# A change to a kernel

A Trainium2 kernel in raw Bass. Each change is traced through the code before it is run; then its result is given, and at the end why.

## The kernel

This version passes the check below. Parts that the changes do not touch are left out, as marked.

~~~python
from contextlib import ExitStack
import concourse.bass as bass
from concourse import mybir
P = 128
D = 64
ALU = mybir.AluOpType
ACT = mybir.ActivationFunctionType
F32 = mybir.dt.float32
F16 = mybir.dt.float16
BF16 = mybir.dt.bfloat16
I32 = mybir.dt.int32
AX_X = mybir.AxisListType.X
EPS = 1e-5
SLOPE = 0.2
# ... lines 15 to 17 left out
INV_SQRT2 = 0.7071067811865476
X_BOUND = float(D) ** 0.5
def gnn_stack(nc, x, adj, w_gat0, w_gat0_t, a_gat0, w0, b0, wa, ba, wh_t, bh, wo_t, bo, gamma, beta,
              w_gat3, w_gat3_t, a_gat3, out):
    B, N, _ = x.shape
    T = N // P
    H = bh.shape[0]
    HALF = N // 2
    TD = T * D
# ... lines 27 to 32 stand in the diff
        def ps(name, shape, dt=F32):
            return ctx.enter_context(nc.psum_tensor(name, shape, dt))
        def sem(name):
            return ctx.enter_context(nc.semaphore(name))
        X = sb("X", [P, B * TD])
        mask_t = sb("mask_t", [P, T, N], BF16)
# ... lines 39 to 45 stand in the diff
        wh = sb("wh", [P, H, D])
        wo = sb("wo", [P, 2, D])
# ... lines 48 to 51 left out
        wa_bc = sb("wa_bc", [P, D])
        ba_bc = sb("ba_bc", [P, D])
        w0_c = sb("w0_c", [P, 1])
        b0_c = sb("b0_c", [P, 1])
        rng_z = sb("rng_z", [P, 2])
        rng_abs = sb("rng_abs", [P, 2])
        rng_log = sb("rng_log", [P, 2])
        pair_lift = sb("pair_lift", [P, 1])
        shift_bc = sb("shift_bc", [P, D])
        ln_sum = sb("ln_sum", [P, T])
        ln_mean = sb("ln_mean", [P, T])
# ... lines 63 to 68 stand in the diff
        h_t = sb("h_t", [P, 2, HALF])
        V = sb("V", [P, 3, T, D + 2])
        ring = sb("ring", [P, NW, N])
        accs = sb("accs", [P, T, D + 1])
        recip = sb("recip", [P, T])
        o = sb("o", [P, TD])
# ... lines 75 to 80 left out
        below = sb("below", [P, TD])
        z_t = sb("z_t", [P, 2, N])
# ... lines 83 to 89 left out
        EV_both = sb("EV_both", [P, 4 * TD])
        EV = EV_both[:, 0:2 * TD].rearrange("p (t n) -> p t n", t=T)
        EV_rest = EV_both[:, 2 * TD:4 * TD].rearrange("p (t n) -> p t n", t=T)
        parts = sb("parts", [P, 2, 3, T, 2 * D], BF16)
        FA = sb("FA", [P, 2, 2, N], F16)
        hi = sb("hi", [P, 2, HALF], F16)
        lo = sb("lo", [P, 2, HALF], F16)
        sq = sb("sq", [P, TD])
# ... lines 98 to 101 left out
        z = EV_both[:, :].rearrange("p (t n) -> p t n", t=T)
        z2, on_xc, leaky, on_y = relu_z, sp_log, score, zt
        on_sum = sb("on_sum", [P, T])
        on_mean = sb("on_mean", [P, T])
# ... lines 106 to 112 stand in the diff
        AX_both = ps("AX", [P, 2, HALF])
        AX = [AX_both[:, k, :] for k in range(2)]
        def tiles(ap):
            return ap.rearrange("p (t d) -> p t d", t=T)
        def x_of(b):
            return tiles(X[:, bass.ds(b * TD, TD)])
        def cols(ap):
            return ap.unsqueeze(2).broadcast_to([P, T, D])
        def chans(ap):
            return ap.unsqueeze(1).broadcast_to([P, T, D])
        def acc_of(t):
            return ACC[:, t // 4, (t % 4) * (D + 1):(t % 4 + 1) * (D + 1)]
        acc_all = ACC[:, :, 0:4 * (D + 1)].rearrange("p a (t n) -> p a t n", t=4)
# ... lines 126 to 132 stand in the diff
            (w_gat_t[:, 0, :], w_gat0_t), (w_gat_t[:, 1, :], w_gat3_t),
            (a_gat[:, 0, :], a_gat0), (a_gat[:, 1, :], a_gat3),
            (wh[0:D, :, :], wh_t), (wh[D:P, :, :], wh_t), (wo[:, :, :], wo_t.rearrange("(c k) d -> k c d", c=2)),
            (bh_bc[:, :, :], bh.partition_broadcast(P)), (bo_bc[:, :], bo.partition_broadcast(P)),
            (gamma_bc[:, :], gamma.partition_broadcast(P)), (beta_bc[:, :], beta.partition_broadcast(P)),
            (wa_bc[:, :], wa.partition_broadcast(P)), (ba_bc[:, :], ba.partition_broadcast(P)),
# ... lines 139 to 145 stand in the diff
        ident_zeroed = sem("ident_zeroed")
        consts_dve = sem("consts_dve")
        ident_made = sem("ident_made")
        consts_made = sem("consts_made")
        mask_row_made = sem("mask_row_made")
        mask_turned = sem("mask_turned")
        mask_copied = sem("mask_copied")
        self_copied = sem("self_copied")
        self_made = sem("self_made")
        wg_full = sem("wg_full")
# ... lines 156 to 161 stand in the diff
        ax_full = [sem("ax_full0"), sem("ax_full1")]
        ax_free = [sem("ax_free0"), sem("ax_free1")]
# ... lines 164 to 183 left out
        x_done = [sem(f"x_done{layer}") for layer in range(4)]
# ... lines 185 to 210 left out
        on_pool = sem("on_pool")
        def wait(eng, s, value):
            if not isinstance(value, int) or value > 0:
                eng.wait_ge(s, value)
        def exists(b):
            return 0 <= b < B
        TILE0 = {0: 0, 2: B * T, 3: B * T * (2 + H)}
# ... lines 218 to 223 stand in the diff
        for b in range(B):
            kinds = [("head", 0), ("head", 1)] + ([("out", None)] if b else []) + [("head", 2), ("head", 3)]
# ... lines 226 to 229 left out
        def is_head(u, h):
            return u is not None and u["kind"] == "head" and u["h"] == h
# ... lines 232 to 237 left out
        AX_AT = {}
# ... lines 239 to 280 left out
        for u in UNITS[:-1]:
# ... lines 282 to 285 left out
            if is_head(u, 0) and u["b"] > 0:
                place_pair("Z", u["b"] - 1, 2)
            if is_head(u, 2) and u["b"] + 1 < B:
                place_norm(2, u["b"] + 1)
            if is_head(u, 3):
                place_pair("Z", u["b"], 0)
        place_pair("Z", B - 1, 2)
        place_values(LAST)
# ... lines 294 to 299 stand in the diff
                if k == B - 2:
# ... lines 301 to 305 left out
        @block.sync
# ... lines 307 to 317 stand in the diff
                sp.wait_ge(hi_made, u["n"] + 1)
                for half in range(2):
                    cols_of = slice(half * HALF, (half + 1) * HALF)
                    own = slice(half * D, (half + 1) * D)
                    sp.dma_start(FA[0:D, par, 0, cols_of], hi[own, par, :]).then_inc(moved, 16)
                    sp.dma_start(FA[D:P, par, 1, cols_of], hi[own, par, :]).then_inc(moved, 16)
                sp.wait_ge(lo_made, u["n"] + 1)
                for half in range(2):
                    cols_of = slice(half * HALF, (half + 1) * HALF)
                    own = slice(half * D, (half + 1) * D)
                    sp.dma_start(FA[D:P, par, 0, cols_of], lo[own, par, :]).then_inc(moved, 16)
                    sp.dma_start(FA[0:D, par, 1, cols_of], lo[own, par, :]).then_inc(moved, 16)
            ov = out.rearrange("b (t p) d -> p b t d", p=P)
            for b in range(B):
                sp.wait_ge(x_done[3], b + 1)
                sp.dma_start(ov[:, b], Xv[:, b]).then_inc(out_written, 16)
            sp.wait_ge(out_written, 16 * B)
        @block.gpsimd
        def _(pool):
# ... lines 337 to 341 left out
            pool.tensor_copy(ident_bf[:, :], ident[:, :]).then_inc(ident_made, 1)
# ... lines 343 to 362 stand in the diff
                pool.tensor_tensor(y, by_half(tiles(ln_xc[:, :])), by_half(cols(ln_rstd[:, :])), ALU.mult)\
                    .then_inc(ln_pool, 1)
            def y_is_read(job):
                k, n = job
                pool.wait_ge(ax_full[k], n + 1)
            def add_diagonal(jt):
                blk = slice(jt * P, (jt + 1) * P)
                pool.wait_ge(mask_copied, T)
                pool.tensor_copy(mask_self_t[:, jt, :], mask_t[:, jt, :]).then_inc(self_copied, 1)
# ... lines 372 to 375 left out
            def gat_divide(layer, b):
                n = G0[layer] + b
                pool.wait_ge(gat_recip, n + 1)
                wait(pool, x_done[layer], b)
                pool.tensor_tensor(tiles(o[:, :]), accs[:, :, 1:D + 1], cols(recip[:, :]), ALU.mult).then_inc(gat_o, 1)
            def gat_add(layer, b):
                if layer == 0:
                    pool.wait_ge(elu_made, b + 1)
# ... lines 384 to 395 stand in the diff
                pool.wait_ge(gat_v_copied, n + 1)
# ... lines 397 to 417 stand in the diff
                        add_diagonal(cur - 2)
# ... lines 419 to 424 left out
            def channel_step(k, par):
                b = k + 4
                if exists(b):
                    wait(pool, ch_zt, b)
                    if b == 0:
                        y_is_read(AX_AT["T", 0, B - 1])
                    ln_scale(1, b)
                b = k + 2
                if exists(b):
                    pool.wait_ge(ch_feat, b + 1)
                    wait(pool, ch_e, b)
# ... lines 436 to 452 left out
            def out_center(n):
                pool.wait_ge(on_dve, 4 * n + 2)
                pool.tensor_tensor(tiles(on_xc[:, :]), tiles(z2[:, :]), cols(on_mean[:, :]), ALU.subtract)\
                    .then_inc(on_pool, 1)
                pool.wait_ge(on_pool, 6 * n + 1)
                pool.tensor_tensor(ln_sq[:, :], on_xc[:, :], on_xc[:, :], ALU.mult).then_inc(on_pool, 1)
            def values(u):
                own = V[:, u["n"] % 3, :, 1:D + 1]
                bias = bo_bc[:, :] if u["kind"] == "out" else bh_bc[:, u["h"], :]
                pool.wait_ge(v_copied, u["n"] + 1)
                pool.tensor_tensor(own, own, chans(bias), ALU.add).then_inc(v_made, 1)
            def divide(u):
                dst = tiles(z2[:, :]) if u["kind"] == "out" else z[:, :, u["h"] * D:(u["h"] + 1) * D]
                pool.wait_ge(z_epi, 3 * u["n"] + 2)
                pool.tensor_tensor(dst, tiles(leaky[:, :]), cols(recip[:, :]), ALU.mult).then_inc(z_epi, 1)
            def dot_unit(u):
# ... lines 469 to 473 left out
                if is_head(u, 3) and b > 0:
                    out_scale(b - 1)
                if is_head(u, 0) and b + 1 < B:
                    ln_center(2, b + 1)
# ... lines 478 to 485 stand in the diff
                divide(UNITS[LAST["n"] - 1])
                values(LAST)
                divide(LAST)
                out_center(B - 1)
# ... lines 490 to 496 stand in the diff
                pool.wait_ge(on_pool, 6 * n + 4)
                pool.tensor_tensor(tiles(on_y[:, :]), tiles(on_y[:, :]), chans(gamma_bc[:, :]), ALU.mult)\
                    .then_inc(on_pool, 1)
                pool.wait_ge(on_pool, 6 * n + 5)
                pool.tensor_tensor(tiles(on_y[:, :]), tiles(on_y[:, :]), chans(beta_bc[:, :]), ALU.add)\
                    .then_inc(on_pool, 1)
# ... lines 503 to 507 left out
        def _(act):
# ... lines 509 to 524 stand in the diff
                act.activation(h_t[:, b % 2, :], AX[k][:, :], ACT.Relu).then_inc(h_ready, 1)
                act.wait_ge(h_ready, H0[layer] + b + 1)
                act.sem_inc(ax_free[k], 1)
            def copy_acc(through=ACT.Copy):
                act.activation(accs_4d, acc_all, through).then_inc(acc_copied, 1)
            def gat_sums(layer, b):
# ... lines 531 to 533 left out
                wait(act, gat_o, G0[layer] + b)
                copy_acc(ACT.Relu if layer == 3 else ACT.Copy)
            def gat_below(b):
                act.wait_ge(gat_o, b + 1)
                act.activation(below[:, :], o[:, :], ACT.Relu, scale=-1.0).then_inc(elu_below, 1)
                act.wait_ge(elu_below, b + 1)
                act.activation(below[:, :], below[:, :], ACT.Exp, scale=-1.0).then_inc(elu_exp, 1)
            def gat_factors(layer, b):
                n, par, buf = G0[layer] + b, b % 2, gat_buf(b)
                for half in range(2):
                    k, at = AX_AT["GV", layer, b, half]
                    act.wait_ge(ax_full[k], at + 1)
                act.activation(halves_of(V[:, buf, :, 1:D + 1]), V_FULL, ACT.Copy).then_inc(gat_v_copied, 1)
# ... lines 547 to 550 left out
                act.activation(V[:, buf, :, 0], f2[:, par, :], ACT.Exp, bias=node_bias[:, par:par + 1], scale=SLOPE)\
                    .then_inc(node_made, 1)
                act.activation(pair_q[:, par, :], f2[:, par, :], ACT.Exp, bias=pair_bias[:, par:par + 1],
                               scale=1.0 - SLOPE).then_inc(pair_made, 1)
                act.wait_ge(f1_full, n + 1)
                act.activation(S[par][:, :], S[par][:, :], ACT.Relu, bias=f2_peak[:, par:par + 1])\
                    .then_inc(gain_clamped, 1)
# ... lines 558 to 568 stand in the diff
                    if cur + 1 < B:
# ... lines 570 to 580 left out
            def channel_step(k, par):
                b = k + 1
                if exists(b):
                    act.wait_ge(ch_ev, b + 1)
                    wait(act, ch_full, b - 1)
                    act.activation(parts[:, 1 - par, 0], EV[:, :, :], ACT.Copy).then_inc(ch_p1, 1)
                b = k + 3
                if exists(b):
                    act.wait_ge(ch_zt, b + 1)
                    act.activation(az[:, :], zt[:, :], ACT.Abs, bias=b0_c[:, :]).then_inc(ch_az, 1)
                    act.wait_ge(ch_az, b + 1)
                    act.activation(sp_log[:, :], az[:, :], ACT.Exp, scale=-1.0).then_inc(ch_exp, 1)
                    act.wait_ge(ch_exp, b + 1)
                    act.activation(sp_log[:, :], sp_log[:, :], ACT.Ln, bias=1.0).then_inc(ch_log, 1)
                b = k + 1
                if exists(b):
                    act.wait_ge(ch_r1, b + 1)
                    act.activation(parts[:, 1 - par, 1], EV_rest[:, :, :], ACT.Copy).then_inc(ch_p2, 1)
                b = k + 2
                if exists(b):
                    act.wait_ge(ch_score, b + 1)
                    wait(act, ch_r1, b)
                    act.activation(EV[:, :, D:2 * D], tiles(score[:, :]), ACT.Exp).then_inc(ch_e, 1)
# ... lines 604 to 618 left out
            def values(u):
# ... lines 620 to 624 left out
                act.activation(halves_of(V[:, u["n"] % 3, :, 1:D + 1]), V_FULL, ACT.Copy).then_inc(v_copied, 1)
# ... lines 626 to 629 left out
            def features(u):
# ... lines 631 to 634 left out
                act.activation(hi[:, buf_of(u), :], AX[k][:, :], ACT.Copy).then_inc(hi_made, 1)
# ... lines 636 to 677 left out
        @block.vector
# ... lines 679 to 720 stand in the diff
                dve.tensor_scalar(ln_ve[:, :], ln_var[:, :], 1.0 / D, EPS, ALU.mult, ALU.add).then_inc(ln_dve, 1)
            def gat_weights(layer, b, jt):
                m, par = TILE0[layer] + T * b + jt, b % 2
                if jt == 0:
                    dve.wait_ge(pair_made, G0[layer] + b + 1)
                    dve.wait_ge(gain_made, G0[layer] + b + 1)
                wait(dve, pv_done, m - NW + 1)
                dve.scalar_tensor_tensor(out=ring[:, jt, :], in0=S[par][:, :], scalar=pair_q[:, par, jt:jt + 1],
                                         in1=mask_t[:, jt, :], op0=ALU.max, op1=ALU.mult).then_inc(weight_done, 1)
            def node_max(layer, b):
                n, par = G0[layer] + b, b % 2
                for half in range(2):
                    k, at = AX_AT["GF", layer, b, half]
                    dve.wait_ge(ax_full[k], at + 1)
                wait(dve, pair_made, n - 1)
# ... lines 736 to 740 left out
                dve.tensor_reduce(f2_max[:, :], f2[:, par, :], AX_X, ALU.max).then_inc(f2_maxed, 1)
            def node_peak(layer, b):
# ... lines 743 to 745 left out
                dve.tensor_reduce(f2_peak[:, par:par + 1], AX[k][:, 0:P], AX_X, ALU.max).then_inc(f2_biased, 1)
                dve.wait_ge(f2_biased, 3 * n + 1)
                dve.sem_inc(ax_free[k], 1)
                dve.tensor_scalar(node_bias[:, par:par + 1], f2_peak[:, par:par + 1], -SLOPE, NODE_LIFT,
                                  ALU.mult, ALU.add).then_inc(f2_biased, 1)
                dve.tensor_scalar(pair_bias[:, par:par + 1], f2_peak[:, par:par + 1], SLOPE - 1.0, PAIR_LIFT,
                                  ALU.mult, ALU.add).then_inc(f2_biased, 1)
            def gat_reciprocal(layer, b):
                n = G0[layer] + b
                dve.wait_ge(acc_copied, UNIT0[layer] + b + 1)
                dve.reciprocal(recip[:, :], accs[:, :, 0]).then_inc(gat_recip, 1)
            def gat_elu(b):
                dve.wait_ge(elu_exp, b + 1)
# ... lines 759 to 783 stand in the diff
                            gat_elu(cur - 1)
# ... lines 785 to 790 left out
                    gat_elu(B - 1)
# ... lines 792 to 798 stand in the diff
                    dve.tensor_scalar(relu_z[:, :], zt[:, :], b0_c[:, :], 0.0, ALU.add, ALU.max).then_inc(ch_relu, 1)
                b = k + 4
                if exists(b):
                    ln_var_of(1, b)
                b = k + 1
                if exists(b):
                    dve.wait_ge(ch_p1, b + 1)
                    dve.tensor_tensor(EV_rest[:, :, :], EV[:, :, :], parts[:, 1 - par, 0], ALU.subtract)\
                        .then_inc(ch_r1, 1)
                b = k + 5
                if exists(b):
                    ln_mean_of(1, b)
                b = k + 3
                if exists(b):
                    dve.wait_ge(ch_log, b + 1)
                    dve.wait_ge(ch_relu, b + 1)
                    wait(dve, ch_ev, b - 1)
                    dve.tensor_tensor(feat[:, 1 - par, :], relu_z[:, :], sp_log[:, :], ALU.add).then_inc(ch_feat, 1)
# ... lines 817 to 822 left out
                if exists(b):
                    wait(dve, x_done[0], B)
                    sums = S[1 - par][:, :].rearrange("p (t n) -> p t n", t=T)
                    dve.wait_ge(ch_full, b + 1)
                    dve.reciprocal(tiles(ch_rden[:, :]), sums[:, :, D:2 * D]).then_inc(ch_recip, 1)
                    dve.wait_ge(ch_recip, b + 1)
                    dve.tensor_tensor(tiles(o[:, :]), sums[:, :, 0:D], tiles(ch_rden[:, :]), ALU.mult).then_inc(ch_o, 1)
                    dve.wait_ge(ch_o, b + 1)
                    dve.tensor_tensor(x_of(b), x_of(b), tiles(o[:, :]), ALU.add).then_inc(x_done[1], 1)
# ... lines 832 to 839 left out
            def epilogue(u):
                dve.wait_ge(acc_copied, UNIT0[2] + u["n"] + 1)
                dve.reciprocal(recip[:, :], accs[:, :, D]).then_inc(z_epi, 1)
                dve.scalar_tensor_tensor(out=tiles(leaky[:, :]), in0=accs[:, :, 0:D], scalar=SLOPE,
                                         in1=accs[:, :, 0:D], op0=ALU.mult, op1=ALU.max).then_inc(z_epi, 1)
            def feature_rest(u):
# ... lines 846 to 848 left out
                dve.tensor_tensor(lo[:, par, :], AX[k][:, :], hi[:, par, :], ALU.subtract).then_inc(lo_made, 1)
                dve.wait_ge(lo_made, u["n"] + 1)
                dve.sem_inc(ax_free[k], 1)
            def norms(u):
                n = 3 * u["n"]
                dve.wait_ge(sq_made, u["n"] + 1)
                dve.tensor_reduce(norm2[:, :], tiles(sq[:, :]), AX_X, ALU.add).then_inc(bound_dve, 1)
                dve.wait_ge(bound_dve, n + 1)
                dve.tensor_reduce(norm2_max[:, :], norm2[:, :], AX_X, ALU.max).then_inc(bound_dve, 1)
            def bias(u):
# ... lines 859 to 861 left out
                dve.tensor_reduce(norm2_all[:, :], AX[k][:, 0:P], AX_X, ALU.max).then_inc(ax_free[k], 1)
# ... lines 863 to 865 left out
            def out_mean(n):
                dve.wait_ge(z_epi, 3 * next(u["n"] for u in UNITS if u["kind"] == "out" and u["b"] == n) + 3)
                dve.tensor_reduce(on_sum[:, :], tiles(z2[:, :]), AX_X, ALU.add).then_inc(on_dve, 1)
                dve.wait_ge(on_dve, 4 * n + 1)
                dve.tensor_scalar(on_mean[:, :], on_sum[:, :], 1.0 / D, None, ALU.mult).then_inc(on_dve, 1)
            def out_var(n):
                dve.wait_ge(on_pool, 6 * n + 2)
                dve.tensor_reduce(on_var[:, :], tiles(ln_sq[:, :]), AX_X, ALU.add).then_inc(on_dve, 1)
                dve.wait_ge(on_dve, 4 * n + 3)
                dve.tensor_scalar(on_ve[:, :], on_var[:, :], 1.0 / D, EPS, ALU.mult, ALU.add).then_inc(on_dve, 1)
            def out_add(n):
                dve.wait_ge(on_pool, 6 * n + 6)
                dve.tensor_tensor(x_of(n), x_of(n), tiles(on_y[:, :]), ALU.add).then_inc(x_done[2], 1)
            def dot_unit(u, jt):
                b, nxt = u["b"], after(u)
                if jt == 0 and is_head(u, 3) and b > 0:
# ... lines 882 to 888 left out
                if jt == 4 and nxt:
                    bias(nxt)
                if jt == 6 and is_head(u, 0) and b + 1 < B:
# ... lines 892 to 899 stand in the diff
                norms(u)
                feature_rest(u)
            def dot_layer():
                bias(UNITS[0])
                for u in UNITS:
# ... lines 905 to 907 left out
                    if u["n"] + 2 == len(UNITS):
                        epilogue(u)
                        features(LAST)
                        bias(LAST)
# ... lines 912 to 922 left out
        def _(pe):
            pe.wait_ge(const_in, 16 * len(consts))
            for layer in range(2):
                for c in range(2):
                    last = pe.matmul(AX[0][c * CUT:(c + 1) * CUT, 2 * layer:2 * layer + 2], w_gat_t[:, layer, :],
# ... lines 928 to 949 stand in the diff
                last.then_inc(ax_full[k], 1)
            def node_tiles(b, t, half, c):
                return h_t[half * D:(half + 1) * D, b % 2, t * P + c * CUT:t * P + (c + 1) * CUT]
            def spread(k, column):
                for c in range(2):
                    last = pe.matmul(AX[k][c * CUT:(c + 1) * CUT, 0:P], column.broadcast_to([P, CUT]), ident[:, :],
                                     start=True, stop=True, skip_group_check=True)
                last.then_inc(ax_full[k], 1)
            def weigh(n, jt, values):
                pe.wait_ge(weight_done, n + 1)
                for t in range(T):
                    for c in range(2):
                        rows = slice(c * CUT, (c + 1) * CUT)
                        last = pe.matmul(acc_of(t)[rows, :], ring[:, jt, t * P + c * CUT:t * P + (c + 1) * CUT],
# ... lines 964 to 966 left out
            def gat_sums(layer, b, jt):
                n, buf = G0[layer] + b, gat_buf(b)
                if jt == 0:
                    pe.wait_ge(v_scaled, n + 1)
                    wait(pe, acc_copied, UNIT0[layer] + b)
# ... lines 972 to 985 left out
            def gat_nodes(layer, b):
# ... lines 987 to 999 left out
                elif layer == 3:
                    pe.wait_ge(exp_done, T * len(UNITS))
                for half in range(2):
                    own = slice(half * D, (half + 1) * D)
                    for c in range(2):
                        last = pe.matmul(S[par][c * CUT:(c + 1) * CUT, half * HALF:(half + 1) * HALF],
                                         w_gat[own, w, D:D + 1].broadcast_to([D, CUT]), h_t[own, par, :],
                                         start=True, stop=True, skip_group_check=True)
                last.then_inc(f1_full, 1)
            def spread_peak(layer, b):
# ... lines 1010 to 1023 stand in the diff
                        if jt == 0 and cur + 1 < B:
# ... lines 1025 to 1031 left out
            def channel_step(k, par):
# ... lines 1033 to 1037 left out
                wait(pe, x_done[1], k - 1)
# ... lines 1039 to 1045 left out
            def dots(m):
# ... lines 1047 to 1050 left out
                if m < 2:
                    pe.wait_ge(x_done[1], B - 1 + jt)
# ... lines 1053 to 1101 left out
            def features(u):
# ... lines 1103 to 1105 left out
                for i in chunks:
                    for half in range(2):
                        own = slice(half * D, (half + 1) * D)
# ... lines 1109 to 1181 left out
~~~

## The check

Each version is built for the chip and then run in the instruction-level simulator with its race detector on. The run must end, and the outputs must be finite and agree with the reference within bounds. A version can fail by a data race, a semaphore race, a deadlock, NaN or inf, wrong values, a read of memory that it has not written, or a refusal by the build. The simulator fills memory that was never written with NaN and refuses most reads of bytes that still belong to an earlier tile. The race detector takes semaphore waits and drains, with what follows from them, as order. Queue order serves between TensorE's matmuls and transposes, except in the row-tile case below; on another engine it does not order a compute instruction's write after an earlier compute instruction's read, whatever the distance. It also counts as data races, when nothing orders them, two engines on one PSUM bank and 32-partition quadrant, reads included; two matmuls from different row tiles of one tiling mode into one bank and quadrant; and two Pool instructions in which different Q7 cores both read or both write the same 16 partitions, the cores being counted from each operand's start partition. A wait on an engine's compute instruction covers its earlier compute instructions. Most reads of SBUF or PSUM bytes last written under another tensor's name are refused, padding included.

## Change 1, to the kernel above

~~~diff
--- before.py
+++ after.py
@@ -27,6 +27,7 @@
     NW = 8
     CUT = P // 2
     LAG = 3
+    EARLY = 4
     with ExitStack() as ctx:
         def sb(name, shape, dt=F32):
             return ctx.enter_context(nc.sbuf_tensor(name, shape, dt))
@@ -39,7 +40,7 @@
         mask_self_t = sb("mask_self_t", [P, T, N], BF16)
         ident = sb("ident", [P, P])
         ident_bf = sb("ident_bf", [P, P], BF16)
-        neg_half = sb("neg_half", [P, T])
+        neg_half = sb("neg_half", [P, EARLY * T])
         w_gat = sb("w_gat", [P, 2, D + 2])
         w_gat_t = sb("w_gat_t", [D, 2, D])
         a_gat = sb("a_gat", [D, 2, 2])
@@ -63,6 +64,10 @@
         ln_var = sb("ln_var", [P, T])
         ln_ve = sb("ln_ve", [P, T])
         ln_rstd = sb("ln_rstd", [P, T])
+        st_mean = sb("st_mean", [P, 2, B * T])
+        st_ve = sb("st_ve", [P, 2, B * T])
+        st_rstd = sb("st_rstd", [P, 2, B * T])
+        st_x = sb("st_x", [P, 2, TD])
         ln_xc = sb("ln_xc", [P, TD])
         ln_sq = sb("ln_sq", [P, TD])
         ln_y = sb("ln_y", [P, TD])
@@ -106,7 +111,7 @@
         on_var = sb("on_var", [P, T])
         on_ve = sb("on_ve", [P, T])
         on_rstd = sb("on_rstd", [P, T])
-        adj_rows = EV_both[:, 0:2 * N].bitcast(I32).rearrange("p (k n) -> p k n", k=2)
+        adj_rows = ring[:, :, :].bitcast(I32)
         mask_row = FA[:, 0, :, :].bitcast(BF16)
         S = [ps("S0", [P, N]), ps("S1", [P, N])]
         ACC = ps("ACC", [P, 2, HALF])
@@ -126,7 +131,7 @@
         V_FULL = AX_both[:, :, 0:T // 2 * D].rearrange("p h (t d) -> p h t d", t=T // 2)
         def halves_of(ap):
             return ap.rearrange("p (h t) d -> p h t d", h=2)
-        MT = [S[k][:, 0:N // 2].bitcast(BF16) for k in range(2)]
+        MT = [ACC[:, k, :].bitcast(BF16) for k in range(2)]
         consts = [
             (w_gat[0:D, 0, 0:D], w_gat0), (w_gat[D:P, 0, 0:D], w_gat0),
             (w_gat[0:D, 1, 0:D], w_gat3), (w_gat[D:P, 1, 0:D], w_gat3),
@@ -139,7 +144,7 @@
             (w0_c[:, :], w0.partition_broadcast(P)), (b0_c[:, :], b0.partition_broadcast(P)),
         ]
         accs_4d = accs[:, :, :].rearrange("p (a t) n -> p a t n", a=2)
-        x_in = sem("x_in")
+        x_in = [sem(f"x_in{b}") for b in range(B)]
         const_in = sem("const_in")
         adj_in = [sem(f"adj_in{t}") for t in range(T)]
         out_written = sem("out_written")
@@ -156,6 +161,11 @@
         wg_copied = sem("wg_copied")
         range_dve = sem("range_dve")
         range_act = sem("range_act")
+        st_mean_made = sem("st_mean_made")
+        st_squared = sem("st_squared")
+        st_var_made = sem("st_var_made")
+        st_rstd_made = sem("st_rstd_made")
+        y_made = sem("y_made")
         ln_dve = sem("ln_dve")
         ln_pool = sem("ln_pool")
         h_ready = sem("h_ready")
@@ -218,6 +228,10 @@
         UNIT0 = {0: 0, 2: B, 3: B * (2 + H)}
         H0 = {0: 0, 2: B, 3: 2 * B}
         G0 = {0: 0, 3: B}
+        def stat_of(ap, layer, b, count=1):
+            return ap[:, layer // 3, b * T:(b + count) * T]
+        def rstd_at(layer, b):
+            return max(b - EARLY + 2, 1) if layer == 0 else B - EARLY + 2 + b
         def gat_buf(b):
             return 2 * (b % 2)
         UNITS = []
@@ -294,6 +308,10 @@
         place_features(LAST)
         place_bound(LAST)
         place_gat(3)
+        def late_stats(layer, cur):
+            if layer == 0:
+                return cur + EARLY if cur + EARLY < B else None
+            return {1: B - 2, 3: B - 1}.get(cur)
         STEPS_BESIDE = {1: -5, 2: -4, 4: -3, 5: -2, 7: -1}
         def channel_layer(step, first_norm, first_unit):
             for k in range(B + 1):
@@ -307,11 +325,12 @@
         def _(sp):
             xv = x.rearrange("b (t p) d -> p b t d", p=P)
             Xv = X[:, :].rearrange("p (b t d) -> p b t d", b=B, t=T)
-            for b in range(B):
-                sp.dma_start(Xv[:, b], xv[:, b]).then_inc(x_in, 16)
+            for b in range(EARLY):
+                sp.dma_start(Xv[:, b], xv[:, b]).then_inc(x_in[b], 16)
             for t in range(T):
-                wait(sp, mask_row_made, t - 1)
-                sp.dma_start(adj_rows[:, t % 2, :], adj[t * P:(t + 1) * P, :]).then_inc(adj_in[t], 16)
+                sp.dma_start(adj_rows[:, t, :], adj[t * P:(t + 1) * P, :]).then_inc(adj_in[t], 16)
+            for b in range(EARLY, B):
+                sp.dma_start(Xv[:, b], xv[:, b]).then_inc(x_in[b], 16)
             for u in UNITS:
                 par = buf_of(u)
                 moved = features_in[par]
@@ -343,20 +362,51 @@
             pool.memset(neg_half[:, :], -0.5).then_inc(consts_made, 1)
             for k in range(3):
                 pool.memset(V[:, k, :, D + 1:D + 2], 1.0).then_inc(consts_made, 1)
-            pool.wait_ge(const_in, 16 * len(consts))
             pool.wait_ge(consts_made, 4)
-            pool.wait_ge(x_in, 16 * B)
+            def stat_center(layer, b):
+                n = G0[layer] + b
+                sx = st_x[:, n % 2, :]
+                wait(pool, st_var_made, 2 * n - 2)
+                pool.wait_ge(st_mean_made, 2 * n + 2)
+                pool.tensor_tensor(tiles(sx), x_of(b), cols(stat_of(st_mean, layer, b)), ALU.subtract)\
+                    .then_inc(st_squared, 1)
+                pool.wait_ge(st_squared, 2 * n + 1)
+                pool.tensor_tensor(sx, sx, sx, ALU.mult).then_inc(st_squared, 1)
+            def stat_rstd(layer, b, count=1):
+                pool.wait_ge(st_var_made, 2 * (G0[layer] + b + count))
+                pool.tensor_tensor(stat_of(st_rstd, layer, b, count), stat_of(st_ve, layer, b, count),
+                                   neg_half[:, 0:count * T], ALU.pow).then_inc(st_rstd_made, 1)
+            def gat_norm(layer, b):
+                n = G0[layer] + b
+                if layer == 0:
+                    pool.wait_ge(x_in[b], 16)
+                pool.wait_ge(st_rstd_made, rstd_at(layer, b))
+                wait(pool, y_made, 2 * n)
+                if layer == 3 and b == 0:
+                    pool.wait_ge(ln_pool, 4 * 2 * B)
+                pool.tensor_tensor(tiles(ln_xc[:, :]), x_of(b), cols(stat_of(st_mean, layer, b)), ALU.subtract)\
+                    .then_inc(y_made, 1)
+                if b > 0:
+                    y_is_read(AX_AT["T", layer, b - 1])
+                elif layer == 3:
+                    y_is_read(AX_AT["T", 2, B - 1])
+                pool.wait_ge(y_made, 2 * n + 1)
+                pool.tensor_tensor(ln_y[:, :].rearrange("p (q h d) -> p h q d", q=T // 2, h=2),
+                                   halves_of(tiles(ln_xc[:, :])), halves_of(cols(stat_of(st_rstd, layer, b))), ALU.mult)\
+                    .then_inc(y_made, 1)
             def ln_center(layer, b):
-                n = layer * B + b
+                n = (layer - 1) * B + b
                 wait(pool, ln_pool, 4 * n)
+                if n == 0:
+                    pool.wait_ge(y_made, 2 * B)
                 pool.wait_ge(ln_dve, 4 * n + 2)
                 pool.tensor_tensor(tiles(ln_xc[:, :]), x_of(b), cols(ln_mean[:, :]), ALU.subtract).then_inc(ln_pool, 1)
                 pool.wait_ge(ln_pool, 4 * n + 1)
                 pool.tensor_tensor(ln_sq[:, :], ln_xc[:, :], ln_xc[:, :], ALU.mult).then_inc(ln_pool, 1)
             def ln_scale(layer, b):
-                n = layer * B + b
+                n = (layer - 1) * B + b
                 pool.wait_ge(ln_dve, 4 * n + 4)
-                pool.tensor_tensor(ln_rstd[:, :], ln_ve[:, :], neg_half[:, :], ALU.pow).then_inc(ln_pool, 1)
+                pool.tensor_tensor(ln_rstd[:, :], ln_ve[:, :], neg_half[:, 0:T], ALU.pow).then_inc(ln_pool, 1)
                 pool.wait_ge(ln_pool, 4 * n + 3)
                 y = tiles(ln_y[:, :]) if layer == 1 else ln_y[:, :].rearrange("p (q h d) -> p h q d", q=T // 2, h=2)
                 by_half = (lambda ap: ap) if layer == 1 else halves_of
@@ -384,12 +434,6 @@
                 else:
                     pool.wait_ge(gat_o, B + b + 1)
                 pool.tensor_tensor(x_of(b), x_of(b), tiles(o[:, :]), ALU.add).then_inc(x_done[layer], 1)
-            def gat_scale(layer, b):
-                if b > 0:
-                    y_is_read(AX_AT["T", layer, b - 1])
-                elif layer == 3:
-                    y_is_read(AX_AT["T", 2, B - 1])
-                ln_scale(layer, b)
             def node_values(layer, b):
                 n, buf = G0[layer] + b, gat_buf(b)
                 own = V[:, buf, :, 1:D + 1]
@@ -397,21 +441,26 @@
                 pool.wait_ge(node_made, n + 1)
                 pool.tensor_tensor(own, own, cols(V[:, buf, :, 0]), ALU.mult).then_inc(v_scaled, 1)
             def gat_layer(layer):
-                for b in range(2):
-                    ln_center(layer, b)
-                    gat_scale(layer, b)
-                ln_center(layer, 2)
+                if layer == 0:
+                    for b in range(EARLY):
+                        stat_center(0, b)
+                    stat_rstd(0, 0, EARLY)
+                gat_norm(layer, 0)
+                gat_norm(layer, 1)
                 node_values(layer, 0)
-                gat_scale(layer, 2)
+                gat_norm(layer, 2)
                 for cur in range(B):
-                    if cur + 3 < B:
-                        ln_center(layer, cur + 3)
+                    late = late_stats(layer, cur)
+                    if late is not None:
+                        stat_center(layer, late)
                     if cur + 1 < B:
                         node_values(layer, cur + 1)
                     if cur > 0:
                         gat_divide(layer, cur - 1)
                     if cur + 3 < B:
-                        gat_scale(layer, cur + 3)
+                        gat_norm(layer, cur + 3)
+                    if late is not None:
+                        stat_rstd(layer, late)
                     if cur > 0 and (layer == 3 or cur < B - 1):
                         gat_add(layer, cur - 1)
                     if layer == 0 and 2 <= cur < 2 + T:
@@ -478,8 +527,12 @@
                 if is_head(u, 1) and b + 1 < B:
                     y_is_read(AX_AT["T", 2, b])
                     ln_scale(2, b + 1)
+                if is_head(u, 1) and b > 1:
+                    stat_center(3, b - 2)
                 if is_head(u, 2) and b > 0:
                     out_center(b - 1)
+                if is_head(u, 3) and b > 1:
+                    stat_rstd(3, b - 2)
             def dot_layer():
                 for u in UNITS[:-1]:
                     dot_unit(u)
@@ -490,7 +543,7 @@
                 out_scale(B - 1)
             def out_scale(n):
                 pool.wait_ge(on_dve, 4 * n + 4)
-                pool.tensor_tensor(on_rstd[:, :], on_ve[:, :], neg_half[:, :], ALU.pow).then_inc(on_pool, 1)
+                pool.tensor_tensor(on_rstd[:, :], on_ve[:, :], neg_half[:, 0:T], ALU.pow).then_inc(on_pool, 1)
                 pool.wait_ge(on_pool, 6 * n + 3)
                 pool.tensor_tensor(tiles(on_y[:, :]), tiles(on_xc[:, :]), cols(on_rstd[:, :]), ALU.mult)\
                     .then_inc(on_pool, 1)
@@ -509,16 +562,6 @@
             nc.scalar.preload_act_table_set("natural_log_exp_and_others")
             for dst, src in consts:
                 act.dma_start(dst, src).then_inc(const_in, 16)
-            for t in range(T):
-                act.wait_ge(mask_turned, t + 1)
-                act.activation(mask_t[:, :, t * P:(t + 1) * P], MT[t % 2][:, :].rearrange("p (j i) -> p j i", j=T),
-                               ACT.Copy).then_inc(mask_copied, 1)
-            act.wait_ge(range_dve, 2)
-            act.activation(rng_abs[:, :], rng_z[:, :], ACT.Abs, bias=b0_c[:, :]).then_inc(range_act, 1)
-            act.wait_ge(range_act, 1)
-            act.activation(rng_log[:, :], rng_abs[:, :], ACT.Exp, scale=-1.0).then_inc(range_act, 1)
-            act.wait_ge(range_act, 2)
-            act.activation(rng_log[:, :], rng_log[:, :], ACT.Ln, bias=1.0).then_inc(range_act, 1)
             def h_relu(layer, b):
                 k, at = AX_AT["T", layer, b]
                 act.wait_ge(ax_full[k], at + 1)
@@ -558,11 +601,30 @@
                 act.wait_ge(gain_clamped, n + 1)
                 act.activation(S[par][:, :], S[par][:, :], ACT.Exp, bias=pair_lift[:, :], scale=SLOPE - 1.0)\
                     .then_inc(gain_made, 1)
+            def mask_copy(t):
+                act.wait_ge(mask_turned, t + 1)
+                act.activation(mask_t[:, :, t * P:(t + 1) * P], MT[t % 2].rearrange("p (j i) -> p j i", j=T),
+                               ACT.Copy).then_inc(mask_copied, 1)
+            def ranges():
+                act.wait_ge(range_dve, 2)
+                act.activation(rng_abs[:, :], rng_z[:, :], ACT.Abs, bias=b0_c[:, :]).then_inc(range_act, 1)
+                act.wait_ge(range_act, 1)
+                act.activation(rng_log[:, :], rng_abs[:, :], ACT.Exp, scale=-1.0).then_inc(range_act, 1)
+                act.wait_ge(range_act, 2)
+                act.activation(rng_log[:, :], rng_log[:, :], ACT.Ln, bias=1.0).then_inc(range_act, 1)
             def gat_layer(layer):
+                if layer == 0:
+                    ranges()
                 h_relu(layer, 0)
                 gat_factors(layer, 0)
                 h_relu(layer, 1)
+                if layer == 0:
+                    for t in range(2):
+                        mask_copy(t)
                 h_relu(layer, 2)
+                if layer == 0:
+                    for t in range(2, T):
+                        mask_copy(t)
                 for cur in range(B):
                     if cur > 0:
                         gat_sums(layer, cur - 1)
@@ -679,42 +741,58 @@
         def _(dve):
             dve.memset(pair_lift[:, :], PAIR_LIFT).then_inc(consts_dve, 1)
             dve.memset(sq[:, 0:1], 0.0).then_inc(consts_dve, 1)
-            for t in range(T):
+            def mask_rows(t):
                 dve.wait_ge(adj_in[t], 16)
                 wait(dve, mask_turned, t - 1)
-                dve.tensor_scalar(mask_row[:, t % 2, :], adj_rows[:, t % 2, :], 0, None, ALU.is_gt)\
-                    .then_inc(mask_row_made, 1)
-            dve.wait_ge(const_in, 16 * len(consts))
-            dve.wait_ge(wg_full, 1)
-            for layer in range(2):
-                dve.tensor_copy(w_gat[:, layer, D:D + 2], AX[0][:, 2 * layer:2 * layer + 2]).then_inc(wg_copied, 1)
-            dve.tensor_scalar(w0_c[:, :], w0_c[:, :], INV_SQRT2, None, ALU.mult).then_inc(range_dve, 1)
-            dve.wait_ge(range_dve, 1)
-            dve.memset(rng_z[:, 0:1], 0.0)
-            dve.tensor_scalar(rng_z[:, 1:2], w0_c[:, :], X_BOUND, None, ALU.mult).then_inc(range_dve, 1)
-            dve.wait_ge(range_dve, 2)
-            dve.wait_ge(range_act, 1)
-            dve.tensor_scalar(rng_z[:, :], rng_z[:, :], b0_c[:, :], 0.0, ALU.add, ALU.max).then_inc(range_dve, 1)
-            dve.wait_ge(range_act, 3)
-            dve.wait_ge(range_dve, 3)
-            dve.tensor_tensor(rng_z[:, :], rng_z[:, :], rng_log[:, :], ALU.add).then_inc(range_dve, 1)
-            dve.wait_ge(range_dve, 4)
-            dve.tensor_tensor(rng_z[:, 0:1], rng_z[:, 0:1], rng_z[:, 1:2], ALU.add).then_inc(range_dve, 1)
-            dve.wait_ge(range_dve, 5)
-            dve.tensor_scalar(shift_bc[:, :], wa_bc[:, :], rng_z[:, 0:1], -0.5, ALU.mult, ALU.mult)\
-                .then_inc(range_dve, 1)
-            dve.wait_ge(range_dve, 6)
-            dve.tensor_tensor(shift_bc[:, :], shift_bc[:, :], ba_bc[:, :], ALU.add).then_inc(range_dve, 1)
-            dve.wait_ge(x_in, 16 * B)
+                dve.tensor_scalar(mask_row[:, t % 2, :], adj_rows[:, t, :], 0, None, ALU.is_gt).then_inc(mask_row_made, 1)
+            def attention_columns():
+                dve.wait_ge(const_in, 16 * len(consts))
+                dve.wait_ge(wg_full, 1)
+                for layer in range(2):
+                    dve.tensor_copy(w_gat[:, layer, D:D + 2], AX[0][:, 2 * layer:2 * layer + 2]).then_inc(wg_copied, 1)
+            def ranges():
+                dve.tensor_scalar(w0_c[:, :], w0_c[:, :], INV_SQRT2, None, ALU.mult).then_inc(range_dve, 1)
+                dve.wait_ge(range_dve, 1)
+                dve.memset(rng_z[:, 0:1], 0.0)
+                dve.tensor_scalar(rng_z[:, 1:2], w0_c[:, :], X_BOUND, None, ALU.mult).then_inc(range_dve, 1)
+                dve.wait_ge(range_dve, 2)
+                dve.wait_ge(range_act, 1)
+                dve.tensor_scalar(rng_z[:, :], rng_z[:, :], b0_c[:, :], 0.0, ALU.add, ALU.max).then_inc(range_dve, 1)
+                dve.wait_ge(range_act, 3)
+                dve.wait_ge(range_dve, 3)
+                dve.tensor_tensor(rng_z[:, :], rng_z[:, :], rng_log[:, :], ALU.add).then_inc(range_dve, 1)
+                dve.wait_ge(range_dve, 4)
+                dve.tensor_tensor(rng_z[:, 0:1], rng_z[:, 0:1], rng_z[:, 1:2], ALU.add).then_inc(range_dve, 1)
+                dve.wait_ge(range_dve, 5)
+                dve.tensor_scalar(shift_bc[:, :], wa_bc[:, :], rng_z[:, 0:1], -0.5, ALU.mult, ALU.mult)\
+                    .then_inc(range_dve, 1)
+                dve.wait_ge(range_dve, 6)
+                dve.tensor_tensor(shift_bc[:, :], shift_bc[:, :], ba_bc[:, :], ALU.add).then_inc(range_dve, 1)
+            def stat_mean(layer, b):
+                n, own = G0[layer] + b, stat_of(st_mean, layer, b)
+                if layer == 0:
+                    dve.wait_ge(x_in[b], 16)
+                else:
+                    dve.wait_ge(x_done[2], b + 1)
+                dve.tensor_reduce(own, x_of(b), AX_X, ALU.add).then_inc(st_mean_made, 1)
+                dve.wait_ge(st_mean_made, 2 * n + 1)
+                dve.tensor_scalar(own, own, 1.0 / D, None, ALU.mult)\
+                    .then_inc(st_mean_made, 1)
+            def stat_var(layer, b):
+                n, own = G0[layer] + b, stat_of(st_ve, layer, b)
+                dve.wait_ge(st_squared, 2 * n + 2)
+                dve.tensor_reduce(own, tiles(st_x[:, n % 2, :]), AX_X, ALU.add).then_inc(st_var_made, 1)
+                dve.wait_ge(st_var_made, 2 * n + 1)
+                dve.tensor_scalar(own, own, 1.0 / D, EPS, ALU.mult, ALU.add)\
+                    .then_inc(st_var_made, 1)
             def ln_mean_of(layer, b):
-                n = layer * B + b
-                if layer > 0:
-                    dve.wait_ge(x_done[layer - 1], b + 1)
+                n = (layer - 1) * B + b
+                dve.wait_ge(x_done[layer - 1], b + 1)
                 dve.tensor_reduce(ln_sum[:, :], x_of(b), AX_X, ALU.add).then_inc(ln_dve, 1)
                 dve.wait_ge(ln_dve, 4 * n + 1)
                 dve.tensor_scalar(ln_mean[:, :], ln_sum[:, :], 1.0 / D, None, ALU.mult).then_inc(ln_dve, 1)
             def ln_var_of(layer, b):
-                n = layer * B + b
+                n = (layer - 1) * B + b
                 dve.wait_ge(ln_pool, 4 * n + 2)
                 dve.tensor_reduce(ln_var[:, :], tiles(ln_sq[:, :]), AX_X, ALU.add).then_inc(ln_dve, 1)
                 dve.wait_ge(ln_dve, 4 * n + 3)
@@ -759,25 +837,36 @@
                 dve.scalar_tensor_tensor(out=o[:, :], in0=below[:, :], scalar=-1.0, in1=o[:, :],
                                          op0=ALU.add, op1=ALU.max).then_inc(elu_made, 1)
             def gat_layer(layer):
-                ln_mean_of(layer, 0)
-                ln_var_of(layer, 0)
-                ln_mean_of(layer, 1)
+                if layer == 0:
+                    stat_mean(0, 0)
+                    stat_mean(0, 1)
+                    for b in range(EARLY):
+                        stat_var(0, b)
+                        if b + 2 < EARLY:
+                            stat_mean(0, b + 2)
+                    attention_columns()
+                    ranges()
                 node_max(layer, 0)
                 node_peak(layer, 0)
-                ln_var_of(layer, 1)
-                ln_mean_of(layer, 2)
-                ln_var_of(layer, 2)
+                if layer == 0:
+                    for t in range(2):
+                        mask_rows(t)
                 node_max(layer, 1)
                 node_peak(layer, 1)
+                if layer == 0:
+                    for t in range(2, T):
+                        mask_rows(t)
+                    dve.wait_ge(mask_copied, T)
                 for cur in range(B):
+                    late = late_stats(layer, cur)
                     for jt in range(T):
                         gat_weights(layer, cur, jt)
-                        if jt == 0 and cur + 3 < B:
-                            ln_mean_of(layer, cur + 3)
+                        if jt == 0 and late is not None:
+                            stat_mean(layer, late)
                         if jt == 2 and cur > 0:
                             gat_reciprocal(layer, cur - 1)
-                        if jt == 3 and cur + 3 < B:
-                            ln_var_of(layer, cur + 3)
+                        if jt == 3 and late is not None:
+                            stat_var(layer, late)
                         if jt == 4 and cur + 2 < B:
                             node_max(layer, cur + 2)
                         if jt == 6 and cur > 0 and layer == 0:
@@ -792,7 +881,7 @@
             def channel_step(k, par):
                 b = k + 3
                 if exists(b):
-                    dve.wait_ge(ln_pool, 4 * (B + b) + 4)
+                    dve.wait_ge(ln_pool, 4 * b + 4)
                     wait(dve, ch_az, b)
                     dve.tensor_scalar(zt[:, :], ln_y[:, :], 0.0, w0_c[:, :], ALU.max, ALU.mult).then_inc(ch_zt, 1)
                     dve.wait_ge(ch_zt, b + 1)
@@ -892,8 +981,12 @@
                     ln_mean_of(2, b + 1)
                 if jt == 6 and is_head(u, 0) and b > 1:
                     out_add(b - 2)
+                if jt == 5 and is_head(u, 1) and b > 1:
+                    stat_mean(3, b - 2)
                 if jt == 6 and is_head(u, 1) and b + 1 < B:
                     ln_var_of(2, b + 1)
+                if jt == 2 and is_head(u, 3) and b > 1:
+                    stat_var(3, b - 2)
                 if jt == 6 and is_head(u, 2) and b > 0:
                     out_mean(b - 1)
             def features(u):
@@ -928,22 +1021,23 @@
                                      a_gat[:, layer, :], start=True, stop=True, skip_group_check=True)
             last.then_inc(wg_full, 1)
             pe.wait_ge(ident_made, 2)
-            for t in range(T):
+            pe.wait_ge(consts_made, 4)
+            def turn_mask(t):
                 pe.wait_ge(mask_row_made, t + 1)
                 wait(pe, mask_copied, t - 1)
                 for jt in range(T):
                     last = pe.transpose(MT[t % 2][:, jt * P:(jt + 1) * P],
                                         mask_row[:, t % 2, jt * P:(jt + 1) * P], ident_bf[:, :])
                 last.then_inc(mask_turned, 1)
-            pe.wait_ge(wg_copied, 2)
-            pe.wait_ge(consts_made, 4)
-            pe.wait_ge(mask_copied, T)
             def take_bank(job):
                 k, at = job
                 wait(pe, ax_free[k], at)
                 return k
             def turn_norm(layer, b):
-                pe.wait_ge(ln_pool, 4 * (layer * B + b) + 4)
+                if layer == 2:
+                    pe.wait_ge(ln_pool, 4 * (B + b) + 4)
+                else:
+                    pe.wait_ge(y_made, 2 * (G0[layer] + b) + 2)
                 k = take_bank(AX_AT["T", layer, b])
                 for q in range(T // 2):
                     last = pe.transpose(AX[k][:, q * P:(q + 1) * P], ln_y[:, q * P:(q + 1) * P], ident[:, :])
@@ -1010,14 +1104,22 @@
                 pe.wait_ge(f2_maxed, G0[layer] + b + 1)
                 spread(take_bank(AX_AT["GN", layer, b]), f2_max[:, 0:1])
             def gat_layer(layer):
+                if layer == 0:
+                    pe.wait_ge(wg_copied, 2)
                 turn_norm(layer, 0)
                 gat_peak(layer, 0)
                 spread_peak(layer, 0)
                 gat_nodes(layer, 0)
                 turn_norm(layer, 1)
+                if layer == 0:
+                    for t in range(2):
+                        turn_mask(t)
                 gat_peak(layer, 1)
                 spread_peak(layer, 1)
                 turn_norm(layer, 2)
+                if layer == 0:
+                    for t in range(2, T):
+                        turn_mask(t)
                 for cur in range(B):
                     for jt in range(T):
                         gat_sums(layer, cur, jt)
~~~

### Trace

1. The diff, in order.
- `EARLY = 4`; `neg_half` grows to [P, 32]; `st_mean`, `st_ve`, `st_rstd` [P,2,B*T] and `st_x` [P,2,TD] are new.
- `adj_rows` moves from `EV_both` to `ring`; `MT` moves from `S` to the two `ACC` banks.
- `x_in` becomes one semaphore per b; five new semaphores `st_*` and `y_made`.
- `stat_of`, `rstd_at`, `late_stats` give indices.
- SP: four x loads, eight adj loads, the remaining x loads.
- Pool: the `const_in` and `x_in` waits go; `stat_center`, `stat_rstd`, `gat_norm` come; the `ln_*` counts drop layer 0.
- Pool dot layer: layer 3 statistics for b-2 are added.
- ACT: mask copies and ranges move into `gat_layer`.
- DVE: mask rows, attention columns and ranges move; statistics are added; `mask_copied` is waited on before the loop.
- PE: `turn_mask` is split 2 + 6; the `wg_copied` wait moves and the `mask_copied` T wait goes.

2. Shapes. `acc_of` uses t // 4 over two ACC banks, so T = 8, N = 1024, HALF = 512. `ACC[:, k, :].bitcast(BF16)` is 512 fp32 words, 1024 bf16, one 2 KiB bank, and eight 128-column transposes fit. `ring` is [P,8,1024] fp32, so `adj_rows[:, t, :]` exists for t = 0..7. Both are views of the same named tensors. SBUF grows by 96 + 4096 + 192·B bytes, about 7 KiB at B = 16; the total cannot be formed.

3. B is not printed. `2 <= cur < 2 + T` for `add_diagonal(cur - 2)` points to B of at least 10. Does layer 3's late table fit? `stat_rstd(3, B-2)` is issued at cur 1 and `gat_norm(3, B-2)` at cur B-5; B-1 at cur 3 against cur B-4. That needs B above 7, so the table agrees with the diagonal loop.

4. `rstd_at` counts. Layer 0: one batched increment for b 0..3, then one per b from 4. For b = 4 the formula gives 2, for b = B-1 it gives B-3, the layer's total. Layer 3, b = 0 gives B-2, the next one. The dot layer makes b = 0..B-3 (head 3, b > 1), and the gat loop the last two. Exact.

5. `st_x` reuse. `wait(pool, st_var_made, 2 * n - 2)` means unit n-2 has been reduced from the same slot. At n = 2 it asks 2: DVE runs mean 0, mean 1, var 0, mean 2, so var 0 comes first and needs only center 0. At n = 3 it asks 4, var 1, issued before mean 3. No cycle. For n = B it asks 2B-2, already reached. Pool's in-place square waits `st_squared` 2n+1.

6. In-place `tensor_scalar(own, own, ...)` follows the reduce with waits at 2n+1 on both `st_mean_made` and `st_var_made`. Each semaphore has one incrementing engine and n rises by one per call, so no different increment can satisfy a wait.

7. Does Pool read X before it lands? `stat_center` waits `st_mean_made`, which follows DVE's `x_in[b]` wait; `gat_norm(0,b)` waits itself. In layer 3 the mean waits `x_done[2]` b+1. `gat_add` writing X later comes after Pool's waits on `st_squared` and `y_made` that cover its reads, and after `st_mean_made` for DVE's read.

8. `ln_xc`. `gat_norm` waits `y_made` 2n before writing it; at layer 3 b = 0 it also waits `ln_pool` 8B, the sum of two layers at four each. `ln_center(1,0)` waits `y_made` 2B. `ln_y` is guarded by `y_is_read` on the preceding transposing job; for layer 1's first write the printed `y_is_read(AX_AT["T", 0, B - 1])` does it.

9. Renumbered counts. `ln_center`/`ln_scale`/`ln_mean_of`/`ln_var_of` all use (layer-1)·B+b; `turn_norm(2,b)` waits 4(B+b)+4; the channel step waits 4b+4. These agree. Uses in left-out lines cannot be checked.

10. Removed waits on Pool: `const_in`. Pool's DMA-filled constants `wa_bc`, `bh_bc`, `bo_bc`, `gamma_bc`, `beta_bc` are first read after layer 0's first `gat_divide`. DVE waits `const_in` in `attention_columns`, and Pool waits `gat_recip` increments issued afterwards, so order follows. ACT's read of `b0_c` follows `range_dve` 2, after the same DVE wait.

11. Removed on PE: `mask_copied` T. It protected S, which the mask no longer uses. For ACC, `weigh` waits `weight_done`, and DVE issues weights only after `dve.wait_ge(mask_copied, T)`, so ACT's last mask read precedes the first accumulating matmul. The Trainium skill's PSUM page has ACT/DVE access to a bank leave the written bits alone and a group's first matmul reset them; the start flags are on a left-out line, unaltered.

12. Ring reuse. DVE reads `adj_rows` and later overwrites `ring[:, jt]`, a write after its own read. Queue order would not serve, but `mask_row_made` to `mask_turned` to `mask_copied` and back to DVE's wait closes the chain for all eight rows.

13. Mask pipeline and banks. `turn_mask(2)` into ACC bank 0 waits `mask_copied` 1; ACT may then read bank 1, a different bank. `mask_rows(2)` waits `mask_turned` 1 before rewriting slot 0. `wg` results in AX[0] are read by DVE before PE's `wg_copied` 2 wait lets `gat_peak(0,0)` write there.

14. Could start-up deadlock? PE: norm 0, peak, nodes, norm 1, masks 0 and 1, peak 1, norm 2, masks 2..7. DVE: peak 0, rows 0 and 1, peak 1, rows 2..7. ACT: ranges, relu 0, factors 0, relu 1, copies 0 and 1, relu 2, copies 2..7. Pool: norm 0, norm 1, values 0, norm 2. Masks 0 and 1 need only rows issued after peak 0; PE's norm 2 needs Pool's values 0, which needs factors 0, long issued; row 4 needs `mask_turned` 3, whose `turn_mask(2)` needs only copy 0. AX jobs keep their former order. No cycle.

15. Steady layer 0 trip, cur = 5: Pool's `stat_center(9)` needs DVE's mean after jt 0; `stat_rstd` needs jt 3's `stat_var`; DVE's jt 3 needs only that center. Pool's `gat_norm(8)` uses the factor made at cur 4. Dot layer: DVE's mean at head 1 jt 5 needs `out_add(b-2)`, issued at head 0 jt 6; `stat_var` at head 3 jt 2 needs a center issued at head 1. Forward only.

16. The riskiest access is DVE's first write of `ring` and PE's first write of `ACC` over the mask staging; `dve.wait_ge(mask_copied, T)` closes both. No fault stands in the printed lines. The forecast is a pass, with left-out `ln_pool` uses and the unprinted B as what remains.

Verdict before the run: it passes the check (chance of passing: 84 in 100).

### Result

The version passed the check. It also gave the right result on a Trainium2 chip.

## Why change 1 passed

A near version failed with a data race:

~~~text
RaceCondition: Single-core race (core 0)
WRITE(st_sum) without proper synchronization with prior op READ(st_sum) which is DVE instruction #4, but this WRITE is only synchronized with DVE instructions through #3.
Prior Instruction I-6845 : DVE TensorScalarPtr wait:S[st_mean_made]>=1 out=[dt.float32@st_mean_set:[[256, 128], [1, 8]]] in=[dt.float32@st_sum_set:[[8, 128], [1, 8]], 0.015625] op0=AluOpType.mult reverse0=False op1=AluOpType.bypass reverse1=False apply_transpose=False is_tensor_scalar_addr=False is_scalar_tensor_tensor=False is_tensor_tensor_scan=False negate_second_output=False  update:S[st_mean_made]++1
[cut]
~~~

From that version to this one (the hunks that bear on the fault; 3 others are left out):

~~~diff
--- before.py
+++ after.py
@@ -65,7 +65,5 @@
         ln_ve = sb("ln_ve", [P, T])
         ln_rstd = sb("ln_rstd", [P, T])
-        st_sum = sb("st_sum", [P, T])
         st_mean = sb("st_mean", [P, 2, B * T])
-        st_var = sb("st_var", [P, T])
         st_ve = sb("st_ve", [P, 2, B * T])
         st_rstd = sb("st_rstd", [P, 2, B * T])
@@ -767,19 +770,19 @@
                 dve.tensor_tensor(shift_bc[:, :], shift_bc[:, :], ba_bc[:, :], ALU.add).then_inc(range_dve, 1)
             def stat_mean(layer, b):
-                n = G0[layer] + b
+                n, own = G0[layer] + b, stat_of(st_mean, layer, b)
                 if layer == 0:
                     dve.wait_ge(x_in[b], 16)
                 else:
                     dve.wait_ge(x_done[2], b + 1)
-                dve.tensor_reduce(st_sum[:, :], x_of(b), AX_X, ALU.add).then_inc(st_mean_made, 1)
+                dve.tensor_reduce(own, x_of(b), AX_X, ALU.add).then_inc(st_mean_made, 1)
                 dve.wait_ge(st_mean_made, 2 * n + 1)
-                dve.tensor_scalar(stat_of(st_mean, layer, b), st_sum[:, :], 1.0 / D, None, ALU.mult)\
+                dve.tensor_scalar(own, own, 1.0 / D, None, ALU.mult)\
                     .then_inc(st_mean_made, 1)
             def stat_var(layer, b):
-                n = G0[layer] + b
+                n, own = G0[layer] + b, stat_of(st_ve, layer, b)
                 dve.wait_ge(st_squared, 2 * n + 2)
-                dve.tensor_reduce(st_var[:, :], tiles(st_x[:, n % 2, :]), AX_X, ALU.add).then_inc(st_var_made, 1)
+                dve.tensor_reduce(own, tiles(st_x[:, n % 2, :]), AX_X, ALU.add).then_inc(st_var_made, 1)
                 dve.wait_ge(st_var_made, 2 * n + 1)
-                dve.tensor_scalar(stat_of(st_ve, layer, b), st_var[:, :], 1.0 / D, EPS, ALU.mult, ALU.add)\
+                dve.tensor_scalar(own, own, 1.0 / D, EPS, ALU.mult, ALU.add)\
                     .then_inc(st_var_made, 1)
             def ln_mean_of(layer, b):
~~~

The weak point is the scratch that successive `stat_mean` and `stat_var` calls use on DVE. Here each call reduces into its own slice: `own = stat_of(st_mean, layer, b)` and `stat_of(st_ve, layer, b)`. The message's row length of 256 equals 2·B·T, so B is 16. The 32 slices of 8 words in each tensor are disjoint, and no later call writes a slice that an earlier call read. Within a call, `dve.wait_ge(st_mean_made, 2 * n + 1)` or its `st_var_made` twin orders the in-place `tensor_scalar` after the reduce.

The near version reduced every unit into one `st_sum` [P, T]. The message names a write of `st_sum` against the read by I-6845, DVE #4, the `tensor_scalar` that waited for `st_mean_made` 1. That write is synchronized only through #3. The writer is likely the reduce of `stat_mean(0, 1)`: its printed wait is `x_in[b]`, which says nothing about #4. `st_var` had the same shape; no message names it.

The deciding rule is the check's own and is confirmed by the message: outside TensorE, queue order does not order a compute instruction's write after an earlier compute instruction's read. Whether the near version would go wrong on the chip is not run. The Trainium skill calls VectorE's queue strict FIFO; its measured stale case is a read after a write, not this one.

The trace in hindsight. Step 6 came nearest: it closed the waits inside a call, but never said that separate slices per unit make reuse between calls safe. Steps 11 and 12 soundly close the mask staging, which step 16 took as the riskiest place.

Step 14's "needs only copy 0" is false: `turn_mask(2)` also waits for `mask_row_made` 3. Step 15's "jt 3 needs only that center" is false of that DVE trip: its `gat_weights` also waits for `pv_done` 36. Neither makes a cycle.

Steps 9 and 14 leaned on left-out lines for other `ln_pool` uses and the order of AX jobs. The pass settles these doubts for the tested run, and the message's row length gives B = 16, making step 2's growth 7264 bytes.

To carry over. When a statistics helper is called for successive units on DVE, check that each unit's reduce writes its own slice, or that a wait covers the earlier unit's read of shared scratch; this checker does not take DVE queue order for a write after a read.
